# A change to a kernel

A Trainium2 kernel in raw Bass for eight cores. Each change is traced through the code before it is run; then its result is given, and at the end why.

## The inputs

From the reference program:

~~~python
kernel_name = 'mk_seq_preln_d1_jaxref_2048_43f538'
~~~

The reference program's inputs, by name, type and shape, before any split over the cores:

~~~text
L0_attn_x: float32 [4, 2048, 2048]
L0_attn_w_dq: float32 [2048, 768]
L0_attn_g_q: float32 [768]
L0_attn_w_uq: float32 [768, 3072]
L0_attn_w_dkv: float32 [2048, 512]
L0_attn_w_kr: float32 [2048, 64]
L0_attn_g_kv: float32 [512]
L0_attn_w_uk: float32 [512, 2048]
L0_attn_w_uv: float32 [512, 2048]
L0_attn_w_o: float32 [2048, 2048]
L0_ffn_wq_gate: int32 [5632, 2048]
L0_ffn_s_gate: float32 [5632]
L0_ffn_wq_up: int32 [5632, 2048]
L0_ffn_s_up: float32 [5632]
L0_ffn_wq_down: int32 [2048, 5632]
L0_ffn_s_down: float32 [2048]
~~~

## The kernel

This version passes the check below. Parts that the changes do not touch are left out, as marked.

~~~python
import math
import numpy as np
import ml_dtypes
import concourse.bass as bass
import concourse.mybir as mybir
from concourse.bass_utils import run_bass_kernel_spmd
F32 = mybir.dt.float32
BF16 = mybir.dt.bfloat16
I32 = mybir.dt.int32
AF = mybir.ActivationFunctionType
ALU = mybir.AluOpType
AX = mybir.AxisListType
S = 2048
DM = 2048
H = 16
NOPE = 128
RD = 64
VD = 128
QL = 768
KVL = 512
HID = 5632
NQ = 1024
# ... lines 23 to 35 left out
UNITS = 24
NU = H * UNITS
KRING = 3
LOOK = 2
LAG = 3
PRING = 6
ORDER = ((0, 0), (0, 1), (0, 2), (0, 3), (0, 4), (1, 0), (0, 5), (1, 1), (0, 6), (1, 2), (0, 7), (1, 3),
         (1, 8), (1, 9), (1, 10), (1, 11), (1, 4), (1, 12), (1, 5), (1, 13), (1, 6), (1, 14), (1, 7), (1, 15))
FIRST = (0, 5)
# ... lines 45 to 50 stand in the diff
C_MID = float(np.float32(2 * np.pi - C_HI))
C_LO = float(np.float64(2 * np.pi) - np.float64(C_HI) - np.float64(np.float32(C_MID)))
INV2PI = float(1.0 / (2 * np.pi))
LOG1E4_32 = float(np.log(10000.0) / 32.0)
class Count:
    def __init__(self, nc, name, table):
        self.guard = nc.semaphore(name)
        self.h = self.guard.__enter__()
        self.name, self.table, self.n = name, table, 0
    def up(self, *key, by=1):
        self.n += by
        self.table[(self.name,) + key] = self.n
        return self.h, by
    def dma(self, *key):
        return self.up(*key, by=16)
    def also(self, *key):
        self.table[(self.name,) + key] = self.n
    def at(self, *key):
        return self.h, self.table.get((self.name,) + key, 1)
    def now(self):
        return self.h, self.n
class Alloc:
# ... lines 73 to 83 left out
    def sb(self, name, shape, dt, side=None):
        return self.put(name, self.nc.sbuf_tensor("%s__%d" % (name, self.k), shape, dt, side=side))
    def ps(self, name, shape, dt=F32):
        return self.put(name, self.nc.psum_tensor("%s__%d" % (name, self.k), shape, dt))
    def free(self, *names):
        for name in sorted(names, key=lambda n: -self.order[n]):
            self.guards.pop(name).__exit__(None, None, None)
            self.order.pop(name)
class Mem:
    pass
def dram(nc):
# ... lines 95 to 97 left out
    d.x_own = inp("x_own", [NQ, DM])
    d.x_oth = inp("x_oth", [NQ, DM])
    d.pos = inp("pos", [128, NT])
    d.second = inp("second", [128, 1])
    d.w_kvr = inp("w_kvr", [128, 16, KVL + RD])
    d.w_cq = inp("w_cq", [128, 16, QL])
    d.g_q_b = inp("g_q_b", [128, QL])
    d.g_kv_b = inp("g_kv_b", [128, KVL])
# ... lines 106 to 108 left out
    d.w_uv = inp("w_uv", [128, 4, H * VD])
    d.w_o = inp("w_o", [H * VD, DM])
# ... lines 111 to 116 left out
    d.y_out = nc.dram_tensor("y", [NQ, DM], F32, kind="ExternalOutput").ap()
    d.x1_scr = nc.dram_tensor("x1_scr", [NQ, DM], F32, kind="Internal").ap()
    return d
def memory(nc):
    al, m = Alloc(nc), Mem()
    m.al = al
    sb, ps = al.sb, al.ps
    def at(name, shape, dt, kb):
        return nc.alloc_sbuf_tensor_at(name, shape, dt, offset=BASE + int(kb * 1024))
    m.iden = sb("iden", [128, 128], BF16)
    m.pick = sb("pick", [128, 255], BF16)
    m.mask = sb("mask", [128, 128], BF16)
    m.ones16 = sb("ones16", [64, 16], BF16)
    m.rec = [sb("rec%d" % i, [128, 2, 2], F32) for i in range(2)]
    m.epsln = sb("epsln", [128, 1], F32)
    m.epsrms = sb("epsrms", [128, 1], F32)
    m.sgate_c = sb("sgate_c", [128, NH], F32)
    m.sup_c = sb("sup_c", [128, NH], F32)
    m.pos = sb("pos", [128, NT], F32)
    m.second = sb("second", [128, 1], F32)
    m.invf = sb("invf", [128, 32], F32)
    m.invfr = sb("invfr", [128, 32], F32)
# ... lines 139 to 149 stand in the diff
    m.gq = at("gq", [128, QL], F32, 159)
    m.idif = at("idif", [128, 128], F32, 46)
    m.mdif = at("mdif", [128, 64], F32, 46.5)
    m.v = at("v", [128, H, 16, VD + 1], BF16, -0.5)
    m.wo_sb = at("wo_sb", [128, 16, DM], BF16, 0)
    m.kvT = at("kvT", [128, 4, S], BF16, 64)
    m.kpe = at("kpe", [65, S], BF16, 80)
    m.cqT = at("cqT", [128, 6, NQ], BF16, 84)
# ... lines 158 to 161 left out
    m.wuv = at("wuv", [128, 4, H * VD], BF16, 124)
    m.h = [at("h%d" % i, [128, DM], BF16, 164 + 4 * i) for i in range(2)]
    m.hT = [at("hT%d" % i, [128, 16, 128], BF16, 172 + 4 * i) for i in range(2)]
    m.gkv = at("gkv", [128, KVL], F32, 198)
    m.wkvr = at("wkvr", [128, 16, KVL + RD], BF16, 180)
    m.qa = at("qa", [128, 32, 32], F32, 152)
    m.qb = at("qb", [128, 32, 32], F32, 156)
    m.qr = [at("qr%d" % i, [128, H, 2, 32], BF16, 160 + 2 * i) for i in range(2)]
    m.qrs = [at("qrs%d" % i, [128, H, RD], BF16, 164 + 2 * i) for i in range(2)]
    m.qsq = [at("qsq%d" % i, [128, 512], BF16, 96 + 2 * i) for i in range(2)]
    m.q = at("q", [128, H, NQ], BF16, 136)
    m.qpe = at("qpe", [65, H, NQ], BF16, 168)
# ... lines 174 to 186 stand in the diff
    m.stg = [at("stg%d" % i, [128, 1024], I32, 168 + 4 * i) for i in range(STG)]
    m.b12 = at("b12", [128, 1024], BF16, 184)
    m.b21 = at("b21", [128, 1024], BF16, 186)
    m.wc = [at("wc%d" % i, [128, 1024], BF16, 188 + 2 * i if i < 2 else 156 + 2 * i if i < 6 else 180 + 2 * i if i < 10 else 64)
            for i in range(SLOTS)]
    m.c5 = [at("c5%d" % i, [128, 512], F32, 66 + 2 * i) for i in range(2)]
    m.c2 = at("c2", [128, 512], F32, 70)
    m.c1 = at("c1", [128, 512], F32, 72)
    m.c3 = at("c3", [128, 512], F32, 74)
    m.gate = at("gate", [128, 2, NQ], BF16, 76)
    m.act = [at("act%d" % i, [128, NQ], BF16, 2 * i if i < 32 else 136 + 2 * (i - 32)) for i in range(NH)]
# ... lines 198 to 201 left out
    m.ps_h = ps("ps_h", [128, 16, 128], BF16)
    m.ps_kv = ps("ps_kv", [128, 512])
    m.ps_v = [ps("ps_v%d" % i, [128, 512]) for i in range(2)]
    m.ps_cq = ps("ps_cq", [128, 1024])
    m.ps_t = ps("ps_t", [128, 8, 128], BF16)
    al.free("ps_t", "ps_cq", "ps_v1", "ps_v0", "ps_kv", "ps_h")
    m.ps_nq = ps("ps_nq", [128, 1024])
    m.ps_q = [ps("ps_q%d" % i, [128, 512]) for i in range(2)]
    m.ps_qp = ps("ps_qp", [128, 32, 32])
    m.ps_qt = ps("ps_qt", [64, 16, 128], BF16)
    al.free("ps_qt", "ps_qp")
    m.ps_q += [ps("ps_q%d" % i, [128, 512]) for i in (2, 3)]
    m.ps_k = [ps("ps_k%d" % i, [128, 512]) for i in range(2)]
    al.free("ps_k1", "ps_k0", "ps_q3", "ps_q2", "ps_q1", "ps_q0", "ps_nq")
    m.ps_s = [ps("ps_s%d" % i, [128, 512]) for i in range(3)]
    m.ps_f = ps("ps_f", [128, 512])
    m.ps_cx = [ps("ps_cx%d" % i, [128, 2, 512]) for i in range(2)]
    al.free("ps_cx1", "ps_cx0", "ps_f", "ps_s2", "ps_s1", "ps_s0")
    m.ps_o = [ps("ps_o%d" % i, [128, 512]) for i in range(6)]
    m.ps_t2 = ps("ps_t2", [128, 16, 128], BF16)
    al.free("ps_t2", *["ps_o%d" % i for i in range(6)])
    m.ps_m = [ps("ps_m%d" % i, [128, 512]) for i in range(8)]
    al.free(*["ps_m%d" % i for i in range(8)])
    m.ps_y = [ps("ps_y%d" % i, [128, 512]) for i in range(8)]
    return m
class Signals:
    def __init__(self, nc, table):
        self.every = []
        def c(name):
            self.every.append(Count(nc, name, table))
            return self.every[-1]
        self.pe, self.dve, self.act, self.pool = c("pe_done"), c("dve_done"), c("act_done"), c("pool_done")
        self.pos_in, self.gkv_in, self.small = c("pos_in"), c("gkv_in"), c("small_in")
        self.x_in = [c("x_in%d" % i) for i in range(6)]
# ... lines 236 to 257 left out
def head_of(u):
    return u // UNITS
def slot_of(u):
    return ORDER[u % UNITS][0]
def block_of(u):
    return ORDER[u % UNITS][1]
def first_of(u):
    return u % UNITS in FIRST
def last_of(u):
    return u % UNITS in LAST
def pass_of(u):
    return 2 * head_of(u) + slot_of(u)
def last_unit(p):
    return p // 2 * UNITS + LAST[p % 2]
# ... lines 272 to 277 left out
def key_step(i):
    return KEY_STEPS.index(i % UNITS) if head_of(i) < H - LOOK and i % UNITS in KEY_STEPS else None
def norm_step(i):
    return NORM_STEPS.index(i % UNITS) if head_of(i) < H - LOOK and i % UNITS in NORM_STEPS else None
def turn_step(i):
    if i % UNITS == TURN_STEPS[0]:
        return 2 * head_of(i)
    if i >= UNITS and i % UNITS == TURN_STEPS[1] - UNITS:
# ... lines 286 to 294 stand in the diff
    return {PEN: ("pe sums", n), KEYS: ("k", h, n), NORMS: ("k sums", h)}[kind]
def sync_program(e, d, m, s):
    def rows(n):
        src = d.x_oth if n < 8 else d.x_own
        e.dma_start(out=m.x[x_slot(n)][:, :], in_=src[(n % 8) * 128:(n % 8 + 1) * 128, :]).then_inc(*s.x_in[x_slot(n)].dma(n))
    rows(0)
    e.dma_start(out=m.pos[:, :], in_=d.pos).then_inc(*s.pos_in.dma("positions"))
    rows(1)
    e.dma_start(out=m.gkv[:, :], in_=d.g_kv_b).then_inc(*s.gkv_in.dma("g kv"))
    for n in range(2, NT):
        if 4 <= n < 8:
            e.wait_ge(*s.act.at("h", n - 4))
        elif n >= 10:
# ... lines 308 to 313 left out
    for h in range(H):
        e.wait_ge(*s.dve.at("bound", h))
        e.dma_start(out=m.qpe[64:65, h, :], in_=m.bnd[h:h + 1, :]).then_inc(*s.bound_in.dma(h))
    sync_second(e, d, m, s)
def gpsimd_program(e, d, m, s):
# ... lines 319 to 339 left out
    for t in range(8):
        b = t % 2
        e.wait_ge(*s.dve.at("q products", t))
        if t >= 2:
            e.wait_ge(*s.pe.at("q turned", t - 2))
            e.wait_ge(*s.act.at("q pe squares", t - 2))
        e.tensor_tensor(m.qr[b][:, :, 0, :], qa[:, :, 0, :], qb[:, :, 1, :], ALU.subtract).then_inc(*pool.up("q lower", t))
        e.tensor_tensor(m.qr[b][:, :, 1, :], qa[:, :, 1, :], qb[:, :, 0, :], ALU.add).then_inc(*pool.up("q rotated", t))
    def key_weights(g):
        e.dma_start(out=m.wuk[g % 2][:, :, :], in_=d.w_uk[g, :, :, :]).then_inc(*s.wuk_in[g % 2].dma(g))
    e.wait_ge(*s.pe.at("q pe", 7))
    key_weights(0)
    e.wait_ge(*s.act.at("h", 7))
# ... lines 353 to 362 stand in the diff
        h, a0 = head_of(i), start_of(i)
        if is_masked(i):
            z0 = a0 // 128 * 128
            e.wait_ge(*s.act.at("exp", i))
            e.tensor_tensor(m.p[:, i % PRING, z0:a0 + 64], m.p[:, i % PRING, z0:a0 + 64], m.mask[:, 64 + z0 - a0:128],
                            ALU.mult).then_inc(*pool.up("masked", i))
        if i % UNITS == 4:
# ... lines 370 to 377 left out
    out_rows(H - 2)
    out_rows(H - 1)
    gpsimd_second(e, d, m, s)
def tensor_program(t, d, m, s):
    pe = s.pe
    def turn(n):
# ... lines 384 to 389 left out
        for c in range(16):
            i = t.transpose(m.ps_h[:, c, :], m.h[n % 2][:, c * 128:(c + 1) * 128], m.iden[:, :])
            if c in (7, 15):
                i.then_inc(*pe.up("turned", n, c // 8))
    def project_kv(n):
# ... lines 395 to 398 left out
        for c in range(16):
            if n == 0 and c % 4 == 0:
                t.wait_ge(*s.wkvr_in[c // 4].at("kvr"))
            i = t.matmul(kv_bank(m, n)[:, :], m.hT[n % 2][:, c, :], m.wkvr[:, c, 0:KVL], start=(c == 0), stop=(c == 15))
        i.then_inc(*pe.up("kv", n))
    def project_rest(n):
# ... lines 405 to 415 left out
        for c in range(16):
            i = t.matmul(m.ps_cq[:, QL:QL + RD], hT[:, c, :], m.wkvr[:, c, KVL:KVL + RD], start=(c == 0), stop=(c == 15))
        i.then_inc(*pe.up("projected", n))
    def turn_kv(n):
# ... lines 420 to 423 left out
        elif n:
            t.wait_ge(*s.act.at("kvT", n - 1))
        for c in range(4):
            t.transpose(m.ps_t[:, c, :], m.kvn[n % 2][:, c * 128:(c + 1) * 128], m.iden[:, :])
        t.transpose(m.ps_t[0:64, 4, :], m.kvn[n % 2][:, KVL:KVL + RD], m.iden[:, :]).then_inc(*pe.up("kv turned", n))
    def turn_cq(n):
        t.wait_ge(*s.dve.at("cq", n))
        t.wait_ge(*s.dve.at("kvT", n))
        for c in range(6):
            i = t.transpose(m.ps_t[:, c, :], m.cqn[n % 2][:, c * 128:(c + 1) * 128], m.iden[:, :])
# ... lines 434 to 485 left out
    def turn_queries(n):
# ... lines 487 to 490 left out
        for h in range(H):
            i = t.transpose(m.ps_qt[:, h, :], rows[:, h, :], m.iden[:, :])
        i.then_inc(*pe.up("q turned", n))
    def query_half(h, n):
# ... lines 495 to 497 left out
            if h < 8:
                if h:
                    t.wait_ge(*(s.act if n else s.dve).at("q", j - 2))
                elif n:
                    t.wait_ge(*s.dve.at("v", 62))
            elif h < 10:
                if h == 8:
                    t.wait_ge(*(s.act if n else s.dve).at("q", j - 2))
                else:
                    t.wait_ge(*s.dve.at("q products", 7))
            else:
                t.wait_ge(*(s.act if n else s.dve).at("q", j - 4))
            for c in range(6):
                i = t.matmul(m.ps_q[n if h < 8 else j % 4][:, :], m.wq[1 + h // 8][:, c, (h % 8) * 128:(h % 8 + 1) * 128],
# ... lines 512 to 521 stand in the diff
            t.wait_ge(*s.wuk_in[g % 2].at(g))
        for c in range(4):
            i = t.matmul(out, m.wuk[g % 2][:, c, (h % 4) * 128:(h % 4 + 1) * 128], m.kvT[:, c, n * 512:(n + 1) * 512],
                         start=(c == 0), stop=(c == 3))
        i.then_inc(*pe.up("k", h, n))
    def key_norms(h, n, out, squares):
        t.wait_ge(*s.dve.at("k squares", h, n))
        r = 127 - 32 * n - h
        t.matmul(out, m.pick[:, r:r + 128], squares, start=(n == 0), stop=(n == 3)).then_inc(*pe.up("k norms", h, n))
    def first_task(j):
        kind, h, n = TASKS[j]
        out = m.ps_k[j % 2][:, :]
        if j >= 2:
            t.wait_ge(*s.dve.at(*task_event(j - 2)))
        else:
# ... lines 537 to 543 stand in the diff
            for k in range(4):
                key_norms(h, k, out, m.first_sq[k][:, :])
    for n in range(8):
        rotated_part(n)
        query_half(n, 0)
        query_half(n, 1)
        if n:
            query_norms(n - 1)
            turn_queries(n - 1)
    turn_queries(7)
    for h in range(8, H):
        j = 2 * (h - TASK_HEAD)
        query_half(h, 0)
# ... lines 557 to 568 stand in the diff
            h, sl, kc, a0 = head_of(i), slot_of(i), block_of(i), start_of(i)
            if i % UNITS == 0:
                t.wait_ge(*s.bound_in.at(h))
            if i >= 3:
                t.wait_ge(*s.act.at("exp", i - 3))
            t.matmul(m.ps_s[i % 3][:, a0:512], m.kno[h % KRING][:, kc * 128:(kc + 1) * 128],
                     m.q[:, h, sl * 512 + a0:(sl + 1) * 512], start=True, stop=False)
            t.matmul(m.ps_s[i % 3][:, a0:512], m.kpe[:, kc * 128:(kc + 1) * 128],
# ... lines 577 to 580 left out
        hk = head_of(i) + LOOK
        n = key_step(i)
        if n is not None:
            if n or hk > LOOK:
                t.wait_ge(*(s.dve.at("k", hk, n - 1) if n else s.dve.at("k sums", hk - 1)))
            project_keys(hk, n, m.ps_f[:, :])
        n = norm_step(i)
        if n is not None:
            if n == 0:
                t.wait_ge(*s.dve.at("k", hk, 3))
            key_norms(hk, n, m.ps_f[:, :], m.ksq[n][:, :])
        if i < LAG:
            continue
        u = i - LAG
        h, kc, a0, b = head_of(u), block_of(u), start_of(u), slot_of(u)
        t.wait_ge(*ready(s, u))
        if u == 0:
            t.wait_ge(*s.pool.at("column of ones"))
        if first_of(u):
            if pass_of(u) >= 2:
                t.wait_ge(*s.dve.at("ctx", pass_of(u) - 2))
            elif b:
                t.wait_ge(*s.dve.at("k sums", LOOK - 1))
        for j in range(a0 // 128, 4):
            i_mm = t.matmul(m.ps_cx[b][:, j // 2, j % 2 * (VD + 1):(j % 2 + 1) * (VD + 1)], m.p[:, u % PRING, j * 128:(j + 1) * 128],
                            m.v[:, h, kc, :], start=first_of(u) and j % 2 == 0, stop=last_of(u) and j == 3,
                            skip_group_check=True)
        i_mm.then_inc(*pe.up("values", u))
    tensor_second(t, d, m, s)
def turn_context(t, m, s, p):
    t.wait_ge(*s.dve.at("ctx rows", p))
    for j in range(4):
        c = 256 * (j // 2 * 4 + 3) + j % 2 * 128
        i = t.transpose(m.ps_cx[p % 2][:, :, :].rearrange("p b c -> p (b c)").bitcast(BF16)[:, c:c + 128],
                        m.cxn[p % 2][:, j * 128:(j + 1) * 128], m.iden[:, :])
    i.then_inc(*s.pe.up("ctx turned", p))
def vector_program(v, d, m, s):
# ... lines 618 to 620 left out
    v.memset(m.ones16[:, :], 1.0).then_inc(*dve.up("ones"))
    v.memset(m.mask[:, 0:64], 0.0).then_inc(*dve.up("mask zeros"))
    v.memset(m.pick[:, :], 0.0).then_inc(*dve.up("zeros"))
    v.memset(m.epsln[:, :], LN_EPS).then_inc(*dve.up("eps"))
    v.memset(m.epsrms[:, :], RMS_EPS).then_inc(*dve.up("eps"))
    v.memset(m.kpe[64:65, :], 1.0).then_inc(*dve.up("ones row"))
# ... lines 627 to 629 left out
    v.tensor_scalar(m.iden[:, :], m.idif[:, :], 0.0, None, ALU.is_equal).then_inc(*dve.up("identity"))
    v.wait_ge(*s.act.at("freq"))
    v.wait_ge(*s.pos_in.at("positions"))
    for n in range(NT):
        v.tensor_scalar(m.ta[:, n, :], m.invf[:, :], m.pos[:, n:n + 1], None, ALU.mult).then_inc(*dve.up("angle"))
    after()
    v.tensor_scalar(m.tk[:, :, :], m.ta[:, :, :], INV2PI, None, ALU.mult).then_inc(*dve.up("turns"))
# ... lines 637 to 640 left out
    for part in (C_HI, C_MID, C_LO):
        after()
        v.tensor_scalar(m.t1[:, :, :], m.tk[:, :, :], part, None, ALU.mult).then_inc(*dve.up("part"))
# ... lines 644 to 647 left out
    def stats(n):
        st = m.st[n % 3]
# ... lines 650 to 652 left out
        for j in range(4):
            v.bn_stats(st[:, 6 * j:6 * j + 6], m.x[x_slot(n)][:, j * 512:(j + 1) * 512]).then_inc(*dve.up("stats", n, j))
        after()
        v.bn_aggr(st[:, 24:26], st[:, 0:24]).then_inc(*dve.up("var", n))
        v.wait_ge(*s.act.at("dev", n))
        v.reciprocal(st[:, 27:28], st[:, 26:27]).then_inc(*dve.up("rdev", n))
        after()
        v.tensor_scalar(st[:, 28:29], st[:, 24:25], st[:, 27:28], -1.0, ALU.mult, ALU.mult).then_inc(*dve.up("shift", n))
# ... lines 661 to 665 left out
    def kv_rows(n):
# ... lines 667 to 672 left out
        v.scalar_tensor_tensor(m.kvn[n % 2][:, 0:KVL], kv_bank(m, n)[:, :], rs[:, 4:5], m.gkv[:, :],
                               ALU.mult, ALU.mult).then_inc(*dve.up("kv", n))
    def rotate_key(n):
        v.wait_ge(*(s.act.at("cq dev", n) if n >= 8 else s.pe.at("projected", n)))
        kr = m.ps_cq[:, QL:QL + RD].rearrange("p (two f) -> p two f", two=2)
        v.tensor_tensor(m.ra[:, 0:2, :], kr, m.cos[:, n, :].unsqueeze(1).to_broadcast([128, 2, 32]), ALU.mult).then_inc(*dve.up("k cos", n))
        v.tensor_tensor(m.ra[:, 2:4, :], kr, m.sin[:, n, :].unsqueeze(1).to_broadcast([128, 2, 32]), ALU.mult).then_inc(*dve.up("k sin", n))
        after()
        v.tensor_sub(m.kvn[n % 2][:, KVL:KVL + 32], m.ra[:, 0, :], m.ra[:, 3, :]).then_inc(*dve.up("k lower", n))
        v.tensor_add(m.kvn[n % 2][:, KVL + 32:KVL + 64], m.ra[:, 1, :], m.ra[:, 2, :]).then_inc(*dve.up("k rotated", n))
    def cq_rows(n):
# ... lines 684 to 688 left out
        v.scalar_tensor_tensor(m.cqn[n % 2][:, :], m.ps_cq[:, 0:QL], rs[:, 5:6], m.gq[:, :],
                               ALU.mult, ALU.mult).then_inc(*dve.up("cq", n))
# ... lines 691 to 704 left out
    v.tensor_scalar(m.tk[:, :, :], m.tk[:, :, :], 2.0, None, ALU.mult).then_inc(*dve.up("sine 2"))
    v.tensor_scalar(m.t2[:, :, :], m.t1[:, :, :], -2.0, 1.0, ALU.mult, ALU.add).then_inc(*dve.up("cosine 2"))
# ... lines 707 to 711 left out
    v.tensor_scalar(m.sin[:, :, :], m.t1[:, :, :], 2.0, None, ALU.mult).then_inc(*dve.up("sin"))
    v.tensor_scalar(m.cos[:, :, :], m.t2[:, :, :], -2.0, 1.0, ALU.mult, ALU.add).then_inc(*dve.up("cos"))
    for n in range(8):
# ... lines 715 to 720 left out
        if n == 7:
            v.wait_ge(*s.small.at("constants"))
            v.tensor_scalar(m.mask[64:128, 64:128], m.mdif[64:128, :], 0.0, m.second[64:128, 0:1], ALU.mult, ALU.add).then_inc(*dve.up("mask"))
# ... lines 724 to 750 left out
    def query_sums(n):
        v.wait_ge(*s.act.at("q pe squares", n))
        v.reduce_sum(m.qsf[:, n % 2, :], m.qrs[n % 2][:, :, :], AX.X).then_inc(*dve.up("q pe sums of", n))
        after()
        v.tensor_copy(m.qs[:, n, :], m.qsf[:, n % 2, :]).then_inc(*dve.up("q pe sums", n))
# ... lines 756 to 758 left out
    for n in range(8):
# ... lines 760 to 762 left out
        v.tensor_tensor(m.qa[:, :, :], m.ps_qp[:, :, :], m.cos[:, 8 + n, :].unsqueeze(1).to_broadcast([128, 32, 32]),
                        ALU.mult).then_inc(*dve.up("q cos", n))
        v.tensor_tensor(m.qb[:, :, :], m.ps_qp[:, :, :], m.sin[:, 8 + n, :].unsqueeze(1).to_broadcast([128, 32, 32]),
                        ALU.mult).then_inc(*dve.up("q products", n))
# ... lines 767 to 769 left out
    query_sums(7)
    def key_rows(h, n, ps):
        v.wait_ge(*s.pe.at("k", h, n))
        v.tensor_copy(m.kno[h % KRING][:, n * 512:(n + 1) * 512], ps).then_inc(*dve.up("k", h, n))
    def key_squares(h, n, out):
        after()
        v.tensor_tensor(out, m.kno[h % KRING][:, n * 512:(n + 1) * 512], m.kno[h % KRING][:, n * 512:(n + 1) * 512],
                        ALU.mult).then_inc(*dve.up("k squares", h, n))
# ... lines 778 to 783 stand in the diff
        for n in range(1, 4):
            v.tensor_copy(m.kmx[0:16, n:n + 1], m.kmx[32 * n:32 * n + 16, 0:1]).then_inc(*dve.up("k max", h, n))
    def bound(h):
        k2, z, r, w = [m.kmx[0:16, 16 + i:17 + i] for i in range(4)]
        after()
        v.reduce_max(k2, m.kmx[0:16, 0:4], AX.X).then_inc(*dve.up("k max of", h))
        after()
        v.tensor_scalar(z.bitcast(I32), k2.bitcast(I32), 0.5, ROOT_BITS, ALU.mult, ALU.add).then_inc(*dve.up("root guess", h))
        after()
        v.reciprocal(r, z).then_inc(*dve.up("over guess", h))
        after()
        v.scalar_tensor_tensor(w, k2, r, z, ALU.mult, ALU.add).then_inc(*dve.up("root", h))
# ... lines 796 to 804 stand in the diff
        if kind == PEN:
            v.wait_ge(*s.pe.at("pe sums", n))
            v.tensor_copy(m.pen[32 * n:32 * n + 16, :], ps[0:16, :]).then_inc(*dve.up("pe sums", n))
        elif kind == KEYS:
            key_rows(h, n, ps[:, :])
# ... lines 810 to 815 stand in the diff
        if h == 8:
            v.wait_ge(*s.pe.at("q", 15))
            v.memset(m.pen[:, :], 0.0).then_inc(*dve.up("pe zeros"))
            after()
# ... lines 820 to 827 stand in the diff
        v.reciprocal(m.rec[p % 2][:, :, :], cx[:, :, :, VD]).then_inc(*dve.up("one over sum", p))
        after()
        if p >= 2:
            v.wait_ge(*s.pe.at("ctx turned", p - 2))
        v.tensor_tensor(m.cxn[p % 2][:, :].rearrange("p (b t c) -> p b t c", b=2, t=2), cx[:, :, :, 0:VD],
                        m.rec[p % 2][:, :, :].unsqueeze(3).to_broadcast([128, 2, 2, VD]), ALU.mult).then_inc(*dve.up("ctx rows", p))
    def context_columns(p):
        h, sl = p // 2, p % 2
        v.wait_ge(*s.pe.at("ctx turned", p))
        v.tensor_copy(m.q[:, h, sl * 512:(sl + 1) * 512].rearrange("p (b c) -> p b c", b=2),
                      m.ps_cx[sl][:, :, :].rearrange("p b c -> p (b c)").bitcast(BF16).rearrange("p (b c) -> p b c", b=2)[:, :, 768:1024]
                      ).then_inc(*dve.up("ctx", p))
    for i in range(NU + LAG):
        hk = head_of(i) + LOOK
# ... lines 842 to 844 left out
        n = key_step(i)
        if n is not None:
            key_rows(hk, n, m.ps_f[:, :])
        if i >= LAG and last_of(i - LAG):
            normalise(pass_of(i - LAG))
        if n is not None:
            key_squares(hk, n, m.ksq[n][:, :])
# ... lines 852 to 858 stand in the diff
    off, c0 = (64, n * 256) if n < 8 else (0, (n - 8) * 256)
    e.wait_ge(*s.pe.at("kv turned", n))
    copy(m.kvT[:, :, c0:c0 + 256].rearrange("p c (b k) -> p c b k", b=2)[:, :, :, off:off + 64],
         m.ps_t[:, 0:4, :].rearrange("p c (b k) -> p c b k", b=2)).then_inc(*count.up("kvT rows", n))
    copy(m.kpe[0:64, c0:c0 + 256].rearrange("p (b k) -> p b k", b=2)[:, :, off:off + 64],
         m.ps_t[0:64, 4, :].rearrange("p (b k) -> p b k", b=2)).then_inc(*count.up("kvT", n))
def scalar_program(a, d, m, s):
# ... lines 866 to 869 left out
    a.activation(m.invf[:, :], m.invfr[:, :], AF.Exp, scale=-LOG1E4_32).then_inc(*act.up("freq"))
    a.wait_ge(*s.dve.at("reduced"))
    a.activation(m.tk[:, :, :], m.ta[:, :, :], AF.Sin, scale=0.25).then_inc(*act.up("sine"))
    def deviation(n):
        st = m.st[n % 3]
        a.wait_ge(*s.dve.at("var", n))
        a.activation(st[:, 26:27], st[:, 25:26], AF.Sqrt, bias=m.epsln[:, 0:1]).then_inc(*act.up("dev", n))
    def normalise(n):
        st = m.st[n % 3]
# ... lines 879 to 881 left out
        a.activation(m.h[n % 2][:, :], m.x[x_slot(n)][:, :], AF.Identity, bias=st[:, 28:29], scale=st[:, 27:28]).then_inc(*act.up("h", n))
# ... lines 883 to 889 left out
    def kv_root(n):
# ... lines 891 to 894 left out
        a.activation(m.kvn[n % 2][:, 0:KVL], kv_bank(m, n)[:, :], AF.Square, accum_out=rs[:, 0:1]).then_inc(*act.up("kv squares", n))
        after()
        a.activation(rs[:, 2:3], rs[:, 0:1], AF.Sqrt, scale=1.0 / KVL, bias=m.epsrms[:, 0:1]).then_inc(*act.up("kv dev", n))
    def cq_root(n):
# ... lines 899 to 902 left out
        a.activation(m.cqn[n % 2][:, :], m.ps_cq[:, 0:QL], AF.Square, accum_out=rs[:, 1:2]).then_inc(*act.up("cq squares", n))
        after()
        a.activation(rs[:, 3:4], rs[:, 1:2], AF.Sqrt, scale=1.0 / QL, bias=m.epsrms[:, 0:1]).then_inc(*act.up("cq dev", n))
# ... lines 906 to 915 left out
    a.activation(m.t2[:, :, :], m.t1[:, :, :], AF.Sqrt, bias=1.0, scale=-1.0).then_inc(*act.up("trig"))
# ... lines 917 to 943 left out
    def rotated_squares(n):
        a.wait_ge(*s.pool.at("q rotated", n))
        if n >= 2:
            a.wait_ge(*s.dve.at("q pe sums", n - 2))
        a.activation(m.qrs[n % 2][:, :, :], m.qr[n % 2][:, :, :, :].rearrange("p h two f -> p h (two f)"),
                     AF.Square).then_inc(*act.up("q pe squares", n))
# ... lines 950 to 952 left out
    def query_rows(h):
        a.wait_ge(*s.pe.at("q", 2 * h + 1))
        a.activation(m.q[:, h, 512:1024], m.ps_q[1 if h < 8 else (2 * h + 1) % 4][:, :], AF.Copy).then_inc(*act.up("q", 2 * h + 1))
        for n in (1, 0):
# ... lines 957 to 960 left out
            if h:
                a.wait_ge(*s.pe.at("q norms", h - 1, n))
            a.activation(m.qsq[n][:, :], m.q[:, h, n * 512:(n + 1) * 512], AF.Square).then_inc(*act.up("q squares", h, n))
    for n in range(8):
        if n:
            rotated_squares(n - 1)
        query_rows(n)
        if n:
            rotated_columns(n - 1)
    rotated_squares(7)
# ... lines 971 to 990 stand in the diff
B22, B12, B11, B21 = range(4)
M5, M3, M1, M2, M4, M6, M7 = range(7)
NM = NH
OUT = {"c12": (0, 1), "c21": (1, 0), "c22": (1, 1), "c11": (0, 0)}
BANKS_Y = (4, 5, 6, 7, 2, 3, 0, 1)
def piece_cast(s, n):
# ... lines 997 to 999 left out
def product_bank(m, i, r):
    return m.ps_m[(5 * i + {M6: M3, M7: M1}.get(r, r)) % 8]
def sync_second(e, d, m, s):
# ... lines 1003 to 1014 left out
    for tt in range(8):
        b = tt % 2
        if tt >= 2:
            e.wait_ge(*s.act.at("ln2 h", tt - 2))
            e.wait_ge(*s.x1_out[b].at(tt - 2))
        else:
            e.wait_ge(*s.pe.at("k", H - 1, 3))
        e.dma_start(out=m.x1t[b][:, :], in_=d.x_own[tt * 128:(tt + 1) * 128, :]).then_inc(*s.xr_in[b].dma("ln2", tt))
# ... lines 1023 to 1026 left out
def gpsimd_second(e, d, m, s):
    for tt in range(8):
        e.wait_ge(*s.dve.at("x1", tt, 3))
        e.dma_start(out=d.x1_scr[tt * 128:(tt + 1) * 128, :], in_=m.x1t[tt % 2][:, :]).then_inc(*s.x1_out[tt % 2].dma(tt))
# ... lines 1031 to 1034 left out
    for ds in range(4):
        for tt in range(8):
            i = ds * 8 + tt
# ... lines 1038 to 1042 left out
            e.dma_start(out=m.x1r[b][:, :],
                        in_=d.x1_scr[tt * 128:(tt + 1) * 128, ds * 512:(ds + 1) * 512]).then_inc(*s.x1_in[b].dma(i))
    for i in range(28, 32):
        b = i % 4
        e.wait_ge(*s.dve.at("y", i))
        e.dma_start(out=d.y_out[(i % 8) * 128:(i % 8 + 1) * 128, 1536:2048], in_=m.y1[b][:, :]).then_inc(*s.y_out[b].dma(i))
    for i in range(28, 32):
        e.wait_ge(*s.y_out[i % 4].at(i))
def o_bank(tt, ds):
    return (tt * 4 + ds) % 6
# ... lines 1053 to 1063 stand in the diff
    def out_part(n, c):
        tt, ds = n // 4, n % 4
        return t.matmul(m.ps_o[n % 6][:, :], m.q[:, c, tt * 128:(tt + 1) * 128],
                        m.wo_sb[:, c, ds * 512:(ds + 1) * 512], start=(c == 0), stop=(c == 15))
    for n in range(6):
        if n == 4:
            t.wait_ge(*s.dve.at("ctx", 2 * H - 2))
# ... lines 1071 to 1076 left out
    turn_context(t, m, s, 2 * H - 1)
# ... lines 1078 to 1080 left out
                t.wait_ge(*s.dve.at("ctx", 2 * c))
                t.wait_ge(*s.wo_in[c].at("o"))
            i = out_part(n, c)
        i.then_inc(*pe.up("o", n // 4, n % 4))
    t.wait_ge(*s.dve.at("ctx", 2 * H - 1))
    for n in range(6, 32):
        t.wait_ge(*s.dve.at("x1", (n - 6) // 4, (n - 6) % 4))
# ... lines 1088 to 1094 stand in the diff
            t.wait_ge(*s.act.at("cast", 4 * i + (B22 if r == M5 else B11)))
        else:
            t.wait_ge(*s.dve.at("mix", i, r))
        n = 5 * i + r - 8
        if r == M6:
            t.wait_ge(*s.dve.at("c12", i))
        elif r == M7:
            t.wait_ge(*s.dve.at("c22 part", i))
        elif n >= 0:
            if n % 5 == M5:
                t.wait_ge(*s.act.at("c5", n // 5))
            elif n % 5 == M3:
                t.wait_ge(*s.dve.at("c22", n // 5))
            elif n % 5 == M1:
                t.wait_ge(*s.dve.at("c11", n // 5))
            elif n % 5 == M2:
# ... lines 1111 to 1125 left out
    t.wait_ge(*s.dve.at("left read", 7))
    product(0, M2)
    t.wait_ge(*s.act.at("right", 7))
# ... lines 1129 to 1140 left out
    for ds in range(4):
        g0 = PIECES + ds * 22
        def part(s0, s1, tt):
            for sec in range(s0, s1):
                for j in range(2):
                    hc = sec * 2 + j
                    i = t.matmul(m.ps_y[BANKS_Y[tt]][:, :], m.act[hc][:, tt * 128:(tt + 1) * 128],
# ... lines 1148 to 1151 left out
        for tt in range(8):
            if ds:
                t.wait_ge(*s.dve.at("y", (ds - 1) * 8 + tt))
            elif tt == 0:
                t.wait_ge(*s.dve.at("c11", NM - 2))
            elif tt == 3:
                t.wait_ge(*s.act.at("c5", NM - 1))
            elif tt == 4:
                t.wait_ge(*s.act.at("c2", NM - 1))
            elif tt == 5:
                t.wait_ge(*s.dve.at("c21", NM - 1))
            elif tt == 6:
                t.wait_ge(*s.dve.at("c22", NM - 1))
            elif tt == 7:
# ... lines 1166 to 1170 left out
        for sec in range(4, 18):
            t.wait_ge(*s.dve.at("cast", g0 + sec))
            for j in range(2):
                hc = sec * 2 + j
                for tt in range(8):
                    i = t.matmul(m.ps_y[BANKS_Y[tt]][:, :], m.act[hc][:, tt * 128:(tt + 1) * 128],
# ... lines 1177 to 1180 left out
        if ds == 0:
            t.wait_ge(*s.dve.at("act", NM - 1, "c11"))
        for tt in range(8):
            part(18, 22, tt).then_inc(*pe.up("y", ds * 8 + tt))
        for sec in range(18, 22):
            pe.also("used", g0 + sec)
def vector_second(v, d, m, s):
# ... lines 1188 to 1198 left out
    def left_first(tt):
        half, cols = tt // 4, slice(tt % 4 * 128, (tt % 4 + 1) * 128)
        turned, x11 = m.ps_t2[:, 0:8, :], m.xc[M3][:, :, cols]
        v.wait_ge(*s.pe.at("h2 turned", tt, 0))
        if half == 0:
            v.tensor_copy(x11, turned).then_inc(*dve.up("left read", tt))
        else:
            v.tensor_sub(m.xc[M6][:, :, cols], turned, x11).then_inc(*dve.up("left less", tt))
    def left_rest(tt):
        half, cols = tt // 4, slice(tt % 4 * 128, (tt % 4 + 1) * 128)
        turned = m.ps_t2[:, 0:8, :]
        x11, x22, less = m.xc[M3][:, :, cols], m.xc[M4][:, :, cols], m.xc[M7][:, :, cols]
        v.wait_ge(*s.act.at("right", tt))
        if half == 0:
            v.wait_ge(*dve.at("left read", tt))
            v.tensor_add(m.xc[M5][:, :, cols], x11, less).then_inc(*dve.up("tok sum", tt))
            return
        v.tensor_add(m.xc[M1][:, :, cols], x11, x22).then_inc(*dve.up("cross sum", tt))
        v.tensor_add(m.xc[M2][:, :, cols], turned, x22).then_inc(*dve.up("left read", tt))
        v.tensor_sub(less, less, x22).then_inc(*dve.up("cross less", tt))
    def blend(i, r):
# ... lines 1220 to 1229 left out
        elif r >= 2:
            v.wait_ge(*s.pe.at("o", 7, 3))
            if r >= 6 or i:
                v.wait_ge(*s.pe.at("h2 turned", 7, 1))
        v.tensor_tensor(slot(m, i, r)[:, :], x[:, :], y[:, :], op).then_inc(*dve.up("mix", i, r))
    def gated(i, which, c):
# ... lines 1236 to 1241 left out
        v.scalar_tensor_tensor(m.act[hc][:, a * 512:(a + 1) * 512], c[:, :], m.sup_c[:, hc:hc + 1],
                               m.gate[:, b, a * 512:(a + 1) * 512], ALU.mult, ALU.mult).then_inc(*dve.up("act", i, which))
    for tt in range(8):
        b = tt % 2
        st = m.st2[b]
        for ds in range(4):
            v.wait_ge(*s.pe.at("o", tt, ds))
            if ds == 0:
                v.wait_ge(*s.xr_in[b].at("ln2", tt))
            xp = m.x1t[b][:, ds * 512:(ds + 1) * 512]
# ... lines 1252 to 1267 stand in the diff
    blend(0, M1)
    left_rest(7)
    blend(0, M4)
    blend(0, M6)
    blend(0, M7)
    for i in range(NM):
        c5 = m.c5[i % 2]
# ... lines 1275 to 1313 left out
    for ds in range(4):
        for sec in range(22):
            n = PIECES + ds * 22 + sec + AHEAD
            if n < PIECES + 88:
                cast(n)
        for tt in range(8):
            i = ds * 8 + tt
# ... lines 1321 to 1324 left out
            v.tensor_mul(m.y1[b][:, :], m.ps_y[BANKS_Y[tt]][:, :], m.sdbc[:, ds * 512:(ds + 1) * 512]).then_inc(*dve.up("scaled", i))
# ... lines 1326 to 1328 left out
def scalar_second(a, d, m, s):
    act = s.act
    def right(tt):
        a.wait_ge(*s.pe.at("h2 turned", tt, 1))
        out = m.xc[M7] if tt < 4 else m.xc[M4]
        a.activation(out[:, :, tt % 4 * 128:(tt % 4 + 1) * 128], m.ps_t2[:, 8:16, :], AF.Copy).then_inc(*act.up("right", tt))
    def cast(i, j):
# ... lines 1336 to 1343 left out
        elif j == B21:
# ... lines 1345 to 1347 left out
        else:
# ... lines 1349 to 1355 left out
            elif i:
                a.wait_ge(*s.pe.at("h2 turned", 7, 1))
            elif r == M2:
                a.wait_ge(*s.pe.at("o", 7, 3))
        a.activation(out[:, :], m.stg[n % STG][:, :], AF.Copy, bias=-128.0).then_inc(*act.up("cast", n))
    def silu(i, which, c):
        if i % 2:
            return
        ta, b = OUT[which]
        a.wait_ge(*s.dve.at(which, i))
        if i:
            a.wait_ge(*s.dve.at("act", i - 1, which))
        a.activation(m.gate[:, b, ta * 512:(ta + 1) * 512], c[:, :], AF.Silu,
                     scale=m.sgate_c[:, i + b:i + b + 1]).then_inc(*act.up("silu", i, which))
# ... lines 1370 to 1384 stand in the diff
    right(7)
    cast(0, B21)
    for i in range(NM):
        c5 = m.c5[i % 2]
        a.wait_ge(*s.pe.at("m", i, M5))
        if i >= 2 and i % 2:
            a.wait_ge(*s.dve.at("act", i - 2, "c11"))
        elif i >= 2:
# ... lines 1393 to 1405 left out
        elif i:
# ... lines 1407 to 1411 left out
def lay_out(table):
    nc = bass.Bass("TRN2", target_bir_lowering=False)
    d, m, s = dram(nc), memory(nc), Signals(nc, table)
# ... lines 1415 to 1422 left out
def build_nc():
    table = {}
    lay_out(table)
    return lay_out(table)
# ... lines 1427 to 1433 left out
def kernel(**inputs):
# ... lines 1435 to 1438 left out
    w_uq = f("L0_attn_w_uq").reshape(QL, H, NOPE + RD)
    w_kr = f("L0_attn_w_kr")
    w = {
        "w_kvr": rows_of(np.concatenate([f("L0_attn_w_dkv"), w_kr], axis=1), 16),
        "w_cq": rows_of(f("L0_attn_w_dq"), 16),
        "w_uq_pe": rows_of(np.ascontiguousarray(w_uq[:, :, NOPE:]).reshape(QL, H * RD), 6),
# ... lines 1445 to 1462 left out
    strips = np.arange(S).reshape(16, 2, 64)
    for core in range(8):
# ... lines 1465 to 1474 left out
    y = np.empty((4, S, DM), dtype=np.float32)
    for core in range(8):
# ... lines 1477 to 1479 left out
~~~

## The check

Each version is built for the chip and then run in the instruction-level simulator with its race detector on. The run must end, and the outputs must be finite and agree with the reference within bounds. A version can fail by a data race, a semaphore race, a deadlock, NaN or inf, wrong values, a read of memory that it has not written, or a refusal by the build. The simulator fills memory that was never written with NaN and refuses most reads of bytes that still belong to an earlier tile. The race detector takes semaphore waits and drains, with what follows from them, as order. Queue order serves between TensorE's matmuls and transposes, except in the row-tile case below; on another engine it does not order a compute instruction's write after an earlier compute instruction's read, whatever the distance. It also counts as data races, when nothing orders them, two engines on one PSUM bank and 32-partition quadrant, reads included; two matmuls from different row tiles of one tiling mode into one bank and quadrant; and two Pool instructions in which different Q7 cores both read or both write the same 16 partitions, the cores being counted from each operand's start partition. A wait on an engine's compute instruction covers its earlier compute instructions. Most reads of SBUF or PSUM bytes last written under another tensor's name are refused, padding included.

## Change 1, to the kernel above

~~~diff
--- before.py
+++ after.py
@@ -45,6 +45,7 @@
 LAST = (10, 23)
 KEY_STEPS = (2, 7, 12, 17)
 NORM_STEPS = (20, 21, 22, 23)
+BOUND_STEP = 8
 TURN_STEPS = (16, 30)
 ROOT_BITS = float(0x1FBD1DF5)
 C_HI = 6.28125
@@ -139,11 +140,12 @@
     m.st = [sb("st%d" % i, [128, 32], F32) for i in range(3)]
     m.st2 = [sb("st2%d" % i, [128, 32], F32) for i in range(2)]
     m.rs = [sb("rs%d" % i, [128, 8], F32) for i in range(2)]
+    m.warm = sb("warm", [128, 1], F32)
     m.qs = sb("qs", [128, 8, 16], BF16)
     m.qsf = sb("qsf", [128, 2, 16], F32)
     m.kmx = sb("kmx", [128, 32], F32)
     m.ra = sb("ra", [128, 4, 32], F32)
-    m.kvn = [sb("kvn%d" % i, [128, KVL + RD], BF16) for i in range(2)]
+    m.kvn = [at("kvn%d" % i, [128, KVL + RD], BF16, -2.75 + 1.125 * i) for i in range(2)]
     m.x = [at("x%d" % i, [128, DM], F32, 8 * i if i < 4 else 140 + 8 * (i - 4)) for i in range(6)]
     m.ta, m.tk, m.t1, m.t2 = [at("trig%d" % i, [128, NT, 32], F32, 32 + 2 * i) for i in range(4)]
     m.cqn = [at("cqn%d" % i, [128, QL], BF16, 156 + 1.5 * i) for i in range(2)]
@@ -174,13 +176,14 @@
     m.kno = [at("kno%d" % i, [128, S], BF16, 108 + 4 * i if i < 2 else 88) for i in range(KRING)]
     m.pen = at("pen", [128, 512], F32, 116)
     m.sums = at("sums", [128, 512], F32, 118)
-    m.bnd = at("bnd", [16, NQ], BF16, 120)
+    m.bnd = at("bnd", [16, NQ], BF16, -2.5)
+    m.kpe_sq = at("kpe_sq", [64, S], BF16, 164)
     m.first_sq = [at("first_sq%d" % i, [128, 512], BF16, 104 + i) for i in range(4)]
     m.wuk = [at("wuk%d" % i, [128, 4, 512], BF16, 100 + 4 * i) for i in range(2)]
     m.ksq = [at("ksq%d" % i, [128, 512], BF16, 84 + i) for i in range(4)]
     m.p = at("p", [128, PRING, 512], BF16, 92)
-    m.cxn = [at("cxn%d" % i, [128, 512], BF16, 98 + i) for i in range(2)]
-    m.qn = at("qn", [16, NQ], F32, 132)
+    m.cxn = [at("cxn%d" % i, [128, 512], BF16, 124 + i) for i in range(2)]
+    m.qn = [at("qn%d" % i, [16, NQ], F32, 120 + 12 * i) for i in range(2)]
     m.x1t = [at("x1t%d" % i, [128, DM], F32, 64 + 8 * i) for i in range(2)]
     m.h2 = [at("h2%d" % i, [128, DM], BF16, 192 + 4 * i) for i in range(2)]
     m.xc = [at("xc%d" % i, [128, 8, 512], BF16, 80 + 8 * i) for i in range(7)]
@@ -286,9 +289,12 @@
         return 2 * head_of(i) - 1
     return None
 PEN, KEYS, NORMS = range(3)
-TASKS = [(PEN, 0, n) for n in range(4)]
+TASKS = []
 for _h in range(LOOK):
-    TASKS += [(KEYS, _h, _n) for _n in range(4)] + [(NORMS, _h, 3)]
+    TASKS += [(KEYS, _h, _n) for _n in range(4)]
+    if _h == 0:
+        TASKS += [(PEN, _h, _n) for _n in range(4)]
+    TASKS += [(NORMS, _h, 3)]
 TASK_HEAD = H - len(TASKS) // 2
 def task_event(j):
     kind, h, n = TASKS[j]
@@ -353,10 +359,11 @@
     e.wait_ge(*s.dve.at("mask"))
     e.memset(m.v[:, :, :, VD:VD + 1], 1.0).then_inc(*pool.up("column of ones"))
     e.wait_ge(*s.pe.at("q", 2 * H - 1))
-    e.wait_ge(*s.pe.at("q norms", H - 1, 1))
-    e.memset(m.p[:, :, :], 0.0).then_inc(*pool.up("p zeros"))
+    e.memset(m.p[:, 1, 0:64], 0.0).then_inc(*pool.up("p zeros", 1))
+    e.memset(m.p[:, 3, 128:192], 0.0).then_inc(*pool.up("p zeros", 3))
     e.wait_ge(*s.pe.at("k norms", LOOK - 1, 3))
     key_weights(1)
+    e.wait_ge(*pool.at("p zeros", 3))
     def out_rows(c):
         e.dma_start(out=m.wo_sb[:, c, :], in_=d.w_o[c * 128:(c + 1) * 128, :]).then_inc(*s.wo_in[c].dma("o"))
     for i in range(NU):
@@ -512,10 +519,16 @@
                              m.cqT[:, c, n * 512:(n + 1) * 512], start=(c == 0), stop=(c == 5))
             i.then_inc(*pe.up("q", j))
     def query_norms(h):
+        if h == 8:
+            t.wait_ge(*s.act.at("q length", 0))
         for n in range(2):
             t.wait_ge(*s.act.at("q squares", h, n))
             t.matmul(m.ps_nq[:, n * 512:(n + 1) * 512], m.pick[:, 127 - h:255 - h], m.qsq[n][:, :],
-                     start=(h == 0), stop=(h == H - 1)).then_inc(*pe.up("q norms", h, n))
+                     start=(h % 8 == 0), stop=(h % 8 == 7)).then_inc(*pe.up("q norms", h, n))
+    def rotated_norms(g):
+        t.wait_ge(*s.dve.at("q pe sums", 7))
+        for n in range(8):
+            t.matmul(m.ps_nq[0:16, n * 128:(n + 1) * 128], m.qs[:, n, :], m.iden[:, :], start=False, stop=False)
     def project_keys(h, n, out):
         g = h // 4
         if h % 4 == 0 and n == 0:
@@ -537,7 +550,7 @@
             t.wait_ge(*s.act.at("q pe", 7))
         if kind == PEN:
             t.wait_ge(*s.act.at("k pe squares", n))
-            t.matmul(out[0:16, :], m.ones16[:, :], m.first_sq[n][0:64, :], start=True, stop=True).then_inc(*pe.up("pe sums", n))
+            t.matmul(out[0:16, :], m.ones16[:, :], m.kpe_sq[:, n * 512:(n + 1) * 512], start=True, stop=True).then_inc(*pe.up("pe sums", n))
         elif kind == KEYS:
             project_keys(h, n, out)
         else:
@@ -557,12 +570,11 @@
         if h >= TASK_HEAD:
             first_task(j)
         query_half(h, 1)
+        if h in (8, 10):
+            rotated_norms(h // 10)
         query_norms(h - 1)
         if h >= TASK_HEAD:
             first_task(j + 1)
-    t.wait_ge(*s.dve.at("q pe sums", 7))
-    for n in range(8):
-        t.matmul(m.ps_nq[0:16, n * 128:(n + 1) * 128], m.qs[:, n, :], m.iden[:, :], start=False, stop=False)
     query_norms(H - 1)
     for i in range(NU + LAG):
         if i < NU:
@@ -778,6 +790,7 @@
     def key_sums(h, ps):
         v.wait_ge(*s.pe.at("k norms", h, 3))
         v.tensor_tensor(m.sums[:, :], ps, m.pen[:, :], ALU.add).then_inc(*dve.up("k sums", h))
+    def key_max(h):
         after()
         v.reduce_max(m.kmx[:, 0:1], m.sums[:, :], AX.X).then_inc(*dve.up("k max", h, 0))
         after()
@@ -796,9 +809,9 @@
         after()
         if h:
             v.wait_ge(*s.bound_in.at(h - 1))
-        else:
-            v.wait_ge(*s.act.at("q length"))
-        v.tensor_scalar(m.bnd[:, :], m.qn[:, :], w, -0.51, ALU.mult, ALU.mult).then_inc(*dve.up("bound", h))
+        if h % 8 == 0:
+            v.wait_ge(*s.act.at("q length", h // 8))
+        v.tensor_scalar(m.bnd[:, :], m.qn[h // 8][:, :], w, -0.51, ALU.mult, ALU.mult).then_inc(*dve.up("bound", h))
     def first_task(j):
         kind, h, n = TASKS[j]
         ps = m.ps_k[j % 2]
@@ -810,6 +823,8 @@
             key_squares(h, n, m.first_sq[n][:, :])
         else:
             key_sums(h, ps[:, :])
+            key_max(h)
+            bound(h)
     for h in range(8, H):
         j = 2 * (h - TASK_HEAD)
         query_rows(h)
@@ -820,8 +835,6 @@
         if h >= TASK_HEAD:
             first_task(j)
             first_task(j + 1)
-    bound(0)
-    bound(1)
     def normalise(p):
         v.wait_ge(*s.pe.at("values", last_unit(p)))
         cx = m.ps_cx[p % 2][:, :, 0:2 * (VD + 1)].rearrange("p b (t c) -> p b t c", c=VD + 1)
@@ -852,7 +865,9 @@
         n = norm_step(i)
         if n == 3:
             key_sums(hk, m.ps_f[:, :])
-            bound(hk)
+        if i % UNITS == BOUND_STEP and LOOK < hk <= H:
+            key_max(hk - 1)
+            bound(hk - 1)
     context_columns(2 * H - 1)
     vector_second(v, d, m, s)
 def kv_columns(copy, e, m, s, count, n):
@@ -971,20 +986,24 @@
     rotated_columns(7)
     a.wait_ge(*s.dve.at("q pe sums", 7))
     def rotated_key_squares(n):
-        a.activation(m.first_sq[n][0:64, :], m.kpe[0:64, n * 512:(n + 1) * 512], AF.Square).then_inc(*act.up("k pe squares", n))
+        a.activation(m.kpe_sq[:, n * 512:(n + 1) * 512], m.kpe[0:64, n * 512:(n + 1) * 512], AF.Square).then_inc(*act.up("k pe squares", n))
     for h in range(8, H):
         if h < 12:
             rotated_key_squares(h - 8)
         query_rows(h)
+        if h == 8:
+            a.wait_ge(*s.pe.at("q norms", 7, 1))
+            a.activation(m.qn[0][:, :], m.ps_nq[0:16, :], AF.Sqrt).then_inc(*act.up("q length", 0))
     a.wait_ge(*s.pe.at("q norms", H - 1, 1))
-    a.activation(m.qn[:, :], m.ps_nq[0:16, :], AF.Sqrt).then_inc(*act.up("q length"))
+    a.activation(m.qn[1][:, :], m.ps_nq[0:16, :], AF.Sqrt).then_inc(*act.up("q length", 1))
+    a.activation(m.warm[:, :], m.epsln[:, :], AF.Exp).then_inc(*act.up("exponential table"))
     for i in range(NU):
         a0 = start_of(i)
         a.wait_ge(*s.pe.at("scores", i))
         if i >= PRING:
             a.wait_ge(*s.pe.at("values", i - PRING))
-        elif i == 0:
-            a.wait_ge(*s.pool.at("p zeros"))
+        elif i in (1, 3):
+            a.wait_ge(*s.pool.at("p zeros", i))
         a.activation(m.p[:, i % PRING, a0:512], m.ps_s[i % 3][:, a0:512], AF.Exp, scale=SCALE).then_inc(*act.up("exp", i))
     scalar_second(a, d, m, s)
 BLOCKS = ((1, 1), (0, 1), (0, 0), (1, 0))
@@ -1053,11 +1072,13 @@
 def tensor_second(t, d, m, s):
     pe = s.pe
     def turn(tt):
-        t.wait_ge(*s.act.at("ln2 h", tt))
+        t.wait_ge(*s.act.at("ln2 h left", tt))
         if tt:
             t.wait_ge(*s.dve.at("left read", tt - 1))
             t.wait_ge(*s.act.at("right", tt - 1))
         for c in range(16):
+            if c == 8:
+                t.wait_ge(*s.act.at("ln2 h", tt))
             i = t.transpose(m.ps_t2[:, c, :], m.h2[tt % 2][:, c * 128:(c + 1) * 128], m.iden[:, :])
             if c in (7, 15):
                 i.then_inc(*pe.up("h2 turned", tt, c // 8))
@@ -1088,7 +1109,7 @@
         for c in range(16):
             i = out_part(n, c)
         i.then_inc(*pe.up("o", n // 4, n % 4))
-        if n % 4 == 3 and n >= 7:
+        if n == 7 or n > 7 and n % 4 == 1:
             turn(n // 4 - 1)
     def product(i, r):
         if r in (M5, M2):
@@ -1252,16 +1273,19 @@
             v.tensor_add(xp, m.ps_o[o_bank(tt, ds)][:, :], xp).then_inc(*dve.up("x1", tt, ds))
             v.wait_ge(*dve.now())
             v.bn_stats(st[:, ds * 6:(ds + 1) * 6], xp).then_inc(*dve.up("x1 stats", tt, ds))
+            if tt >= 2 and ds == 2:
+                left_first(tt - 1)
+                left_rest(tt - 1)
         v.wait_ge(*dve.now())
         v.bn_aggr(st[:, 24:26], st[:, 0:24]).then_inc(*dve.up("ln2 var", tt))
-        if tt:
-            left_first(tt - 1)
+        if tt == 1:
+            left_first(0)
         v.wait_ge(*s.act.at("ln2 dev", tt))
         v.reciprocal(st[:, 27:28], st[:, 26:27]).then_inc(*dve.up("ln2 rdev", tt))
         v.wait_ge(*dve.now())
         v.tensor_scalar(st[:, 28:29], st[:, 24:25], st[:, 27:28], -1.0, ALU.mult, ALU.mult).then_inc(*dve.up("ln2 shift", tt))
-        if tt:
-            left_rest(tt - 1)
+        if tt == 1:
+            left_rest(0)
         if tt == 4:
             blend(0, M3)
     left_first(7)
@@ -1370,15 +1394,19 @@
     for tt in range(8):
         b = tt % 2
         st = m.st2[b]
+        if tt >= 2:
+            right(tt - 1)
         a.wait_ge(*s.dve.at("ln2 var", tt))
         a.activation(st[:, 26:27], st[:, 25:26], AF.Sqrt, bias=m.epsln[:, 0:1]).then_inc(*act.up("ln2 dev", tt))
         a.wait_ge(*s.dve.at("ln2 shift", tt))
         if tt >= 2:
             a.wait_ge(*s.pe.at("h2 turned", tt - 2, 1))
-        a.activation(m.h2[b][:, :], m.x1t[b][:, :], AF.Identity, bias=st[:, 28:29],
+        a.activation(m.h2[b][:, 0:1024], m.x1t[b][:, 0:1024], AF.Identity, bias=st[:, 28:29],
+                     scale=st[:, 27:28]).then_inc(*act.up("ln2 h left", tt))
+        a.activation(m.h2[b][:, 1024:2048], m.x1t[b][:, 1024:2048], AF.Identity, bias=st[:, 28:29],
                      scale=st[:, 27:28]).then_inc(*act.up("ln2 h", tt))
-        if tt:
-            right(tt - 1)
+        if tt == 1:
+            right(0)
         if tt in (2, 3):
             cast(0, tt - 2)
     cast(0, B11)
~~~

### Trace

1. Hunks in order.
- `BOUND_STEP = 8`: new constant.
- memory: new `warm`; `kvn` moves to -2.75 KiB.
- memory: `bnd` to -2.5, new `kpe_sq` at 164, `cxn` to 124/125, `qn` split at 120 and 132.
- `TASKS`: four KEYS of head 0, four PEN, NORMS 0, four KEYS of head 1, NORMS 1.
- Pool: two small `p zeros` memsets, one wait dropped, one added.
- TensorE: `ps_nq` accumulates in two groups; `rotated_norms(g)` at h = 8 and 10; PEN reads `kpe_sq`.
- VectorE: `key_max` split from `key_sums`; `bound` in the tasks and at step 8; `qn[h // 8]`.
- ScalarE: squares into `kpe_sq`, two square roots, a warm-up Exp, new `p zeros` waits.
- Second half: `ln2 h left`, the `turn` schedule, places of `left_first`, `left_rest`, `right`.

2. Low addresses. `kvn` holds 576 bf16 = 1152 B = 1.125 KiB, so the pair covers -2.75 to -0.5, meeting `m.v` at -0.5. The pool gives back 2304 B, gains `warm` (4 B a partition), and the `at` area reaches 2304 B lower. `BASE` is not printed; net growth is 4 B plus padding. `bnd` covers -2.5 to -0.5 over `kvn`; its first write follows `pe.at("k norms", 0, 3)`, far behind `kv turned` 15 on TensorE. No clash is visible.

3. `kpe_sq` covers 164 to 168, which is also `qrs` and heads 14 and 15 of `m.q` (136 + 2h). ScalarE waits for `"q pe sums", 7`, so `qrs` has been read. PEN tasks 4 to 7 run at h = 11 and 12, since `TASK_HEAD = 16 - 14 // 2 = 9`. Head 14 of `m.q` is written after `q` 28 or 29, which TensorE issues behind task 7. Closed by that wait.

4. `qn` and `ps_nq`. At h = 8, `rotated_norms(0)` precedes `query_norms(7)`; ScalarE reads after `"q norms", 7, 1`. At h = 9, `query_norms(8)` waits for `"q length", 0` and starts with `start=True`, which the Trainium skill's PSUM page says clears the bank's written bits. At h = 10, `10 // 10 = 1` adds the rotated part to the second group. Rows h < 8 come from `qn0`, the rest from `qn1`. `rotated_norms(0)` waits for `"q pe sums", 7`, which needs nothing from TensorE after `q turned` 7. No cycle.

5. `p`. The multiply reads from `z0`; unit 1 needs columns 0:64 of slot 1 and unit 3 needs 128:192 of slot 3, if `start_of` gives 64 per diagonal block (it is left out). Units 6 and 10 reuse slots that units 0 and 4 filled there. Pool waits for `p zeros` 3 before reading. Slots 1 and 3 lie at 93 and 95 in `cqT`, whose readers end by `"q", 31`. Slots 4 and 5 overlie `qsq`, but ScalarE has waited for `"q norms", 15, 1`. Dropping the Pool wait is harmless.

6. Task order on TensorE. Task j waits for `task_event(j - 2)`. With h = 9 to 15 the pairs are (0,1) (2,3) (4,5) (6,7) (8,9) (10,11) (12,13). Task 8, NORMS 0, waits for event 6, `"pe sums", 2`, and in `key_norms` for `"k squares", 0, k`, all from tasks 0 to 3. Bank `ps_k[0]` is free then, and `first_sq` is rewritten only after VectorE's wait on `"k norms", 0, 3`.

7. Task order on VectorE, with `pen`. Tasks 4 to 7 run `v.tensor_copy(m.pen[32 * n:32 * n + 16, :], ...)`; task 7 writes partitions 96 to 111. Task 8 then runs
`v.wait_ge(*s.pe.at("k norms", h, 3))` and
`v.tensor_tensor(m.sums[:, :], ps, m.pen[:, :], ALU.add)`.
Question: does anything make the copy of n = 3 finish before that read? `key_sums` has no `after()` in front of its add; the one it had is behind the add, now in `key_max`.

8. What `"k norms", 0, 3` proves. By step 6 TensorE has seen VectorE up to `"pe sums", 2`. The wait on event 7 belongs to task 9, behind task 8 on the queue. Between tasks 7 and 8 TensorE has `query_half(13, 0)`, j = 26, waiting for `dve "q"` 22, head 11, earlier than task 6. `query_norms(11)` depends on head 11's squares, also earlier; `query_norms(12)` comes after task 8. So the signal says nothing about `"pe sums", 3`.

9. Other routes. On VectorE, only `query_rows(13)` stands between tasks 7 and 8. Its body is left out; its TensorE source `q` 26 proves no more, by step 8. `bound(0)`, which the first bound DMA waits for, comes after the add. In the earlier order PEN came first, and head 0's four `key_squares` calls each began with `after()`, so `pen` was covered before `key_sums`. Now those four calls precede the PEN copies. The Trainium skill's VectorE page says a same-engine read-after-write is not made safe by the pipeline drain, and this code puts `after()` or `dve.now()` between such pairs, for instance after the `pen` memset. The printed lines therefore leave the copy and the add unordered in partitions 96 to 111.

10. Second head: `key_sums(1)` at task 13 is behind head 1's `key_squares`, so `pen` is covered there. Only the first sum is exposed. `sums` itself is safe, since `bound` has several `after()` calls behind the reduction.

11. Main loop. `key_sums` for head 2 is at i = 23, `bound(2)` at i = 32 (hk = 3), scores of head 2 at i = 48. The last, `bound(15)`, is at head 14, hk = 16. The next `key_sums` is at i = 47, after the reduction. `bound(8)` waits for `"q length", 1`, long done. No deadlock.

12. Second half. `turn(0)` stays at n = 7; `turn(1)` at n = 9 needs `x1` of row 1, from product 7. VectorE's `left_first(1)` at tt = 2, ds = 2 uses product 10, behind `turn(1)`; ScalarE runs `right(1)` before waiting for `ln2 var` 2, so `left_rest(1)` is served. At the end, `turn(6)` at n = 29 precedes product 30. The two halves of `h2` have their own waits before transposes 0 and 8. No cycle and no early read.

13. Forecast. The addresses, the regrouped norms and the second half hold on the printed lines. The fault is the moved PEN block: `key_sums(0)` reads `m.pen` with no wait covering `"pe sums", 3`, on every schedule. It needs only the detector to notice the unordered pair, so a data race in SBUF is expected first. The remaining doubt is whether the unseen `query_rows` on VectorE waits on its own engine.

Verdict before the run: it fails with a data race (chance of passing: 10 in 100).

### Result

The version failed with a data race.

~~~text
RaceCondition: Single-core race (core 0)
READ(pen_91) without proper synchronization with prior op WRITE(pen_91) which is DVE instruction #397, but this READ is only synchronized with DVE instructions through #396.
Prior Instruction I-12474 : DVE TensorCopy out=[dt.float32@pen_91_set+49152:[[512, 16], [1, 512]]] in=[dt.float32@ps_k1__40_set:[[512, 16], [1, 512]]]  update:S[dve_done]++1
Current Instruction I-12478 : DVE TensorTensor out=[dt.float32@sums_92_set:[[512, 128], [1, 512]]] in=[dt.float32@ps_k0__39_set:[[512, 128], [1, 512]], dt.float32@pen_91_set:[[512, 128], [1, 512]]] op=AluOpType.add  update:S[dve_done]++1
~~~

## Trying a fix

Steps 7 to 9 found this fault. WRITE is task 7's `pen` copy, I-12474, DVE instruction #397; READ is head 0's `k sums` add, I-12478, synchronized only through #396. The repair supplies the missing VectorE completion wait at that consumer; step 10 covers head 1.

~~~diff
--- before.py
+++ after.py
@@ -790,4 +790,5 @@
     def key_sums(h, ps):
         v.wait_ge(*s.pe.at("k norms", h, 3))
+        v.wait_ge(*dve.at("pe sums", 3))
         v.tensor_tensor(m.sums[:, :], ps, m.pen[:, :], ALU.add).then_inc(*dve.up("k sums", h))
     def key_max(h):
~~~

The new wait names the last of the four `pen` copies, so all of them have completed before any add reads the tensor. Its increment stands earlier on the same queue, so no cycle arises, and no count or address changes. The remaining risk is a second fault hidden by the first, at an overlay or wait in left-out lines; the printed order makes a pass more likely. Chance of passing: 80 in 100.

The patched version read memory that it had not written, or went out of bounds.

~~~text
RuntimeError: Attempt to read data for psum tensor ps_nq__32 (id: 7) accessed memory that's potentially conflicting with
  - ps_s0__41 (line 80, 
~~~

### A second try, on top of the first

The first cause is gone: the `pen` race is not reported, and another fault that it hid now shows. The message, cut after the first conflict, says a read of `ps_nq` meets bytes now under `ps_s0`. `ps_nq` is freed before `ps_s` is placed. Score 0 has no `exp` wait because of `if i >= 3`; it waits for `bound_in` of head 0. The change made `bound(0)` wait only for `"q length", 0`, where the single square root stood before. TensorE can thus write `ps_s[0]` after `query_norms(H - 1)` while ScalarE has yet to read `ps_nq` into `qn[1]`. With `ps_s` placed in these banks, a repair must order `"q length", 1` before the first scores. One wait ahead of the loop also covers `ps_s[1]`, and leaves the early bounds in place.

~~~diff
--- before.py
+++ after.py
@@ -577,4 +577,5 @@
             first_task(j + 1)
     query_norms(H - 1)
+    t.wait_ge(*s.act.at("q length", 1))
     for i in range(NU + LAG):
         if i < NU:
~~~

ScalarE signals `"q length", 1` after reading both halves of `ps_nq`, so no score can replace either bank too early. Its own source is `"q norms", H - 1, 1`, issued on TensorE ahead of the new wait, so no cycle arises. Other banks are guarded by the last query squares and the task events, the former likely through left-out waits. A later overlay that relied on the old, late `bound(0)` is the main remaining risk. Chance of passing: 82 in 100.

The patched version passed the check.

The run confirms that both waits together pass the check; the patched version was not run on a chip. The patch cures both faults: the second wait orders ScalarE's read of `ps_nq` before any score writes `ps_s`. The overlap that it removes, of the first score with the last square root, is the second fault itself. The same wait inside the loop at `i == 0` would also do. The change's other hunks were not tested alone.

## Why change 1 failed

The first rule comes from the message and from the Trainium skill's VectorE page: the drain does not make a same-engine read-after-write safe. Before the change, the `after()` in head 0's `key_squares` calls came behind the PEN copies and covered them. That page measures stale tails between consecutive ops; here `query_rows(13)`, not printed, and a TensorE wait lie between, and the page says one intervening op removed its case. Harm on a chip is therefore unclear, not run.

The second rule: a PSUM tensor placed over a freed one shares its banks, and freeing it in the builder orders no engine, so the new writer must wait for the old one's last reader. `ps_nq` lay in banks that `ps_s` takes over. Before the change, `bound(0)` waited for the one `"q length"`, behind the last norms, and the first scores waited for the DMA of that bound. Splitting the square root took the last read of `ps_nq` out of that chain.

The trace in hindsight. The forecast for the change was right about the first fault: steps 7 and 8 decided it, tracing the wait chain to `"pe sums", 2`. The first message settles the doubt that steps 9 and 13 leave, since the unseen `query_rows` lines gave no cover for the copy. The trace missed the second fault. Step 4 checks the two groups and the square root between them, but not who writes the banks of `ps_nq` after the last square root, and step 13's statement that the regrouped norms hold is false.

Step 2 rested on the unprinted `BASE`, and step 5 on the unprinted `start_of`. One detail of step 5 is false: slots 4 and 5 do not both overlie `qsq`. `p` covers 92 to 98 KiB and the two `qsq` buffers are 1 KiB each at 96 and 98, so slot 4 overlies the first and slot 5 lies in the gap between them; the step's conclusion does not depend on it. Step 6's reasons about `first_sq` and `"k squares", 0, k` hold on a recount.

To carry over. When a block of writes is moved later in one engine's queue, recheck each later read of that buffer on the same engine: the waits that once covered the write may now come before it, and another engine's signal covers only what that engine had waited for. When a signal is split in two and a consumer keeps the earlier half, recheck every reuse of memory that the single signal had guarded.
